# A change to a kernel

A Trainium2 kernel in Tile for eight cores. Each change is traced through the code before it is run; then its result is given, and at the end why.

## The inputs

From the reference program:

~~~python
kernel_name = 'mk_prb_d1_jaxref_r8_41c45a'
~~~

The reference program's inputs, by name, type and shape, before any split over the cores:

~~~text
L0_attn_x: bfloat16 [32, 256, 128]
L0_attn_Wq: bfloat16 [128, 128]
L0_attn_bq: bfloat16 [128]
L0_attn_Wk: bfloat16 [128, 128]
L0_attn_bk: bfloat16 [128]
L0_attn_Wv: bfloat16 [128, 128]
L0_attn_bv: bfloat16 [128]
L0_attn_Wo: bfloat16 [128, 128]
L0_attn_bo: bfloat16 [128]
L0_ffn_weight: bfloat16 [128, 128]
L0_ffn_bias: bfloat16 [128]
~~~

## The kernel

This version passes the check below.

~~~python
import numpy as np
import concourse.bass as bass
import concourse.tile as tile
from concourse import mybir
from concourse.libnrt import (
    PhysicalAddress,
    get_dma_mask_from_physical,
    logical_to_physical_core_id,
)
DT = mybir.dt
AF = mybir.ActivationFunctionType
ALU = mybir.AluOpType
AX = mybir.AxisListType
ENG = mybir.EngineType
BF = DT.bfloat16
F32 = DT.float32
NB = 4
H = 16
VW = 10
SAFE = 1e18
EXP_SCALE = float(1.0 / np.sqrt(8.0))
VELT = float(2**20)
SUBN = float(1.5 * 2**14)
FMAX = 448.0
HOT = {2: 2, 4: 2, 5: 2, 6: 1, 9: 1, 10: 3, 11: 2, 12: 1, 13: 1, 14: 2, 15: 2, 16: 1, 17: 2, 18: 1, 19: 1, 20: 2, 21: 2}
def input_shard_spec():
    return {"L0_attn_x": (("core_a", "core_b", "hbm"), None, None)}
def _tables():
    import ml_dtypes
    d = np.arange(128)
    inv = 1.0 / 10000.0 ** ((d // 2).astype(np.float64) / 64.0)
    col = np.arange(256)
    pos = 2 * (col % 128) + col // 128
    ang = pos[None, :] * inv[:, None]
    sign = np.where(d % 2 == 0, -1.0, 1.0)[:, None]
    rope = np.stack([np.cos(ang), np.sin(ang) * sign], axis=1)
    ident = np.eye(128)
    perm = ident[:, d ^ 1]
    eye = np.concatenate([ident, perm], axis=1)
    mask = np.stack([((d % 32) // 8 == j) for j in range(4)], axis=1)
    bf = ml_dtypes.bfloat16
    return rope.astype(bf), eye.astype(bf), mask.astype(bf)
def kernel(tc, ins, outs):
    nc = tc.nc
    x = ins["L0_attn_x"]
    out = outs[0]
    rope_np, eye_np, mask_np = _tables()
    rope_d = nc.inline_tensor(np.concatenate([rope_np.reshape(128, 512), mask_np], axis=1), name="ropetab")
    eye_d = nc.inline_tensor(eye_np, name="eyetab")
    from contextlib import ExitStack
    with ExitStack() as es:
        cp = es.enter_context(tc.tile_pool(name="const", bufs=1))
        wk = es.enter_context(tc.tile_pool(name="work", bufs=2))
        pb = es.enter_context(tc.tile_pool(name="probs", bufs=6))
        ps_s = es.enter_context(tc.tile_pool(name="ps_s", bufs=2, space=bass.MemoryType.PSUM))
        ps_o = es.enter_context(tc.tile_pool(name="ps_o", bufs=1, space=bass.MemoryType.PSUM))
        ps_w = es.enter_context(tc.tile_pool(name="ps_w", bufs=1, space=bass.MemoryType.PSUM))
        every = cp.tile([1, 8], F32, name="every")
        flags = cp.tile([1, 8], F32, name="flags")
        recvx = cp.tile([128, 8, 1024], BF, name="recvx")
        recv = [cp.tile([128, 8, 256], BF, name=f"recv{b}") for b in range(NB)]
        with tc.collective(
            replica_groups=[list(range(8))],
            shared_outs=[every[:], flags[:], recvx[:]] + [r[:] for r in recv],
            sems=3 + NB,
        ) as cc:
            fallback = _body(tc, nc, ins, x, out, rope_d, eye_d, cp, wk, pb, ps_s, ps_o, ps_w, every, flags, recvx, recv, cc)
        fallback()
def _body(tc, nc, ins, x, out, rope_d, eye_d, cp, wk, pb, ps_s, ps_o, ps_w, every, flags, recvx, recv, cc):
    xt = cp.tile([128, NB, 2, 128], BF, name="xt")
    xv = x[:, :, :].rearrange("b (p i) d -> b p (i d)", i=2)
    eye = cp.tile([128, 256], BF, name="eye")
    ropem = cp.tile([128, 516], BF, name="ropem")
    wq = cp.tile([128, 128], BF, name="wq")
    wkk = cp.tile([128, 128], BF, name="wkk")
    wv = cp.tile([128, 128], BF, name="wv")
    wo = cp.tile([128, 128], BF, name="wo")
    wf = cp.tile([128, 128], BF, name="wf")
    bl = cp.tile([128, 4, 128], BF, name="bl")
    rb = cp.tile([128, 128], BF, name="rb")
    bvc = cp.tile([128, 1], BF, name="bvc")
    ones = cp.tile([128, 256], BF, name="ones")
    onef = cp.tile([1, 128], F32, name="onef")
    eps = cp.tile([128, 1], F32, name="eps")
    wT = cp.tile([128, 4, 128], BF, name="wT")
    wT2 = cp.tile([128, 2, 128], BF, name="wT2")
    st6 = cp.tile([128, NB * 2, 6], F32, name="st6")
    mv = cp.tile([128, NB * 2, 2], F32, name="mv")
    lnv = cp.tile([128, NB * 2], F32, name="lnv")
    rstd = cp.tile([128, NB * 2], F32, name="rstd")
    xn = cp.tile([128, NB * 2, 128], BF, name="xn")
    xT = cp.tile([128, NB, 256], BF, name="xT")
    qk = cp.tile([128, NB, 2, 256], BF, name="qk")
    qm = cp.tile([128, NB, 4, 256], BF, name="qm")
    vp = [cp.tile([128, 2, 544], BF, name=f"vp{b}") for b in range(NB)]
    onez = cp.tile([128, 160], BF, name="onez")
    amx = cp.tile([128, 2], F32, name="amx")
    ams = cp.tile([1, 2], F32, name="ams")
    scl = cp.tile([128, 8], F32, name="scl")
    wfq = cp.tile([128, 128], BF, name="wfq")
    wfT = cp.tile([128, 128], BF, name="wfT")
    wfb = cp.tile([128, 128], BF, name="wfb")
    fsc = cp.tile([128, 1], F32, name="fsc")
    xqT = cp.tile([128, NB, 256], BF, name="xqT")
    xb = cp.tile([128, NB, 2, 128], F32, name="xb")
    rz = cp.tile([128, NB, 256], F32, name="rz")
    lz = cp.tile([128, 256], F32, name="lz")
    zero = cp.tile([128, 1], F32, name="zero")
    outt = [cp.tile([128, 2, 128], BF, name=f"outt{b}") for b in range(NB)]
    warm = cp.tile([128, 256], BF, name="warm")
    row = cp.tile([1, 2], F32, name="row")
    bvb = cp.tile([128, 128], BF, name="bvb")
    bb = cp.tile([128, 1, 128], F32, name="bb")
    chk = cp.tile([128, NB], F32, name="chk")
    chkf = cp.tile([1, 1], F32, name="chkf")
    fl = cp.tile([1, 8], F32, name="fl")
    fls = cp.tile([1, 1], F32, name="fls")
    ok = cp.tile([1, 1], DT.int32, name="ok")
    onec = cp.tile([128, 1], F32, name="onec")
    def swap_bias():
        for m in range(2):
            sw = bl[0:1, 2:4, :].rearrange("p q (a two) -> p q a two", two=2)
            st = bl[0:1, 0:2, :].rearrange("p q (a two) -> p q a two", two=2)
            nc.gpsimd.tensor_copy(sw[:, :, :, m], st[:, :, :, 1 - m])
    nc.vector.memset(bl[:].rearrange("p a c -> p (a c)").bitcast(F32), 0.0)
    nc.sync.dma_start(out=xt[:, 0, :, :].rearrange("p i d -> p (i d)"), in_=xv[0])
    nc.sync.dma_start(out=eye[:], in_=eye_d[:, :])
    nc.sync.dma_start(out=wq[:], in_=ins["L0_attn_Wq"][:, :])
    nc.sync.dma_start(out=wkk[:], in_=ins["L0_attn_Wk"][:, :])
    nc.sync.dma_start(out=xt[:, 1, :, :].rearrange("p i d -> p (i d)"), in_=xv[1])
    nc.sync.dma_start(out=ropem[:], in_=rope_d[:, :])
    nc.sync.dma_start(out=wv[:], in_=ins["L0_attn_Wv"][:, :])
    nc.sync.dma_start(out=wo[:], in_=ins["L0_attn_Wo"][:, :])
    nc.sync.dma_start(out=xt[:, 2:NB, :, :].rearrange("p b i d -> p b (i d)"), in_=xv[2:NB].rearrange("b p c -> p b c"))
    nc.sync.dma_start(out=wf[:], in_=ins["L0_ffn_weight"][:, :])
    nc.vector.memset(warm[:], 1.0)
    nc.vector.memset(onec[:], 1.0)
    nc.vector.memset(eps[:], 1e-5)
    nc.vector.memset(onef[:], 1.0)
    nc.vector.memset(zero[:], 0.0)
    for b in range(2, NB):
        nc.gpsimd.memset(vp[b][:].rearrange("p k c -> p (k c)").bitcast(F32), 0.0)
    nc.gpsimd.dma_start(out=bl[0:1, 0, :], in_=ins["L0_attn_bq"][:].rearrange("(a d) -> a d", a=1))
    nc.gpsimd.dma_start(out=bl[0:1, 1, :], in_=ins["L0_attn_bk"][:].rearrange("(a d) -> a d", a=1))
    nc.gpsimd.memset(ones[:], 1.0)
    swap_bias()
    nc.gpsimd.memset(onez[:], 0.0)
    nc.gpsimd.memset(onez[:].rearrange("p (j c) -> p j c", c=40)[:, :, 0:8], 1.0)
    nc.gpsimd.memset(rb[:], 0.0)
    nc.gpsimd.dma_start(out=rb[0:1, :], in_=ins["L0_attn_bo"][:].rearrange("(a d) -> a d", a=1))
    nc.gpsimd.dma_start(out=rb[1:2, :], in_=ins["L0_ffn_bias"][:].rearrange("(a d) -> a d", a=1))
    nc.gpsimd.dma_start(out=bvc[:], in_=ins["L0_attn_bv"][:].rearrange("(p a) -> p a", a=1))
    ident = eye[:, 0:128]
    perm = eye[:, 128:256]
    cosb = ropem[:, 0:256].unsqueeze(1).broadcast_to([128, 2, 256])
    sinb = ropem[:, 256:512].unsqueeze(1).broadcast_to([128, 2, 256])
    mask = ropem[:, 512:516]
    nc.gpsimd.tensor_copy(bvb[:], bvc[:].broadcast_to([128, 128]))
    nc.gpsimd.memset(fl[:], 0.0)
    xt2 = xt[:].rearrange("p b i d -> p (b i d)")
    def arms():
        for arm in tc.SwitchCoreId([ENG.Pool, ENG.SP], n=256):
            rank = arm.logical % 8
            node = arm.node_id_4 & 1
            dst = logical_to_physical_core_id(arm.logical - rank, node, trn_type="TRN2")
            inc = 0
            for r in range(1, 8):
                src = logical_to_physical_core_id(arm.logical - rank + r, node, trn_type="TRN2")
                inc += bin(get_dma_mask_from_physical(src, dst)).count("1")
            def send(o, i, sem):
                pa = PhysicalAddress.from_phys(dst)
                cc.remote_dma(
                    o, i, remote_sem=cc.sems[sem], pid=pa.pnc, routing_id=pa.rid,
                    dma_engine_mask=get_dma_mask_from_physical(arm.pa.phys, dst),
                )
            yield rank, inc, send
    for rank, inc, send in arms():
        if rank == 0:
            nc.gpsimd.tensor_copy(recvx[:, 0, :], xt2)
        else:
            send(recvx[:, rank, :], xt2, 2 + NB)
    def pw_tile():
        return ps_w.tile([128, 512], F32, name="pw")
    def stats_dve(t0, t1):
        for t in range(t0, t1):
            nc.vector.bn_stats(st6[:, t, :], xt[:, t // 2, t % 2, :])
        for t in range(t0, t1):
            nc.vector.bn_aggr(mv[:, t, :], st6[:, t, :])
    def stats_act(t0, t1):
        nc.scalar.activation(lnv[:, t0:t1], mv[:, t0:t1, 1], AF.Ln, bias=eps[:])
        nc.scalar.activation(rstd[:, t0:t1], lnv[:, t0:t1], AF.Exp, scale=-0.5)
    def norm(dst, t):
        nc.vector.tensor_scalar(dst[:, t, :], xt[:, t // 2, t % 2, :], mv[:, t, 0:1], rstd[:, t : t + 1], ALU.subtract, ALU.mult)
    st = {}
    def tr_x(key, pw, bs):
        st[key] = pw
        for q, b in enumerate(bs):
            for i in range(2):
                nc.tensor.transpose(pw[:, 128 * q + 64 * i : 128 * q + 64 * i + 64].bitcast(BF), xn[:, 2 * b + i, :], ident)
    def ev_x(key, bs):
        nc.vector.tensor_copy(xT[:, bs[0] : bs[0] + len(bs), :].rearrange("p b c -> p (b c)"), st[key][:, 0 : 128 * len(bs)].bitcast(BF))
    def bias_mm(w, p=None, hot=0):
        st["p", w] = p = pw_tile() if p is None else p
        heat(p, hot)
        for z in range(2):
            nc.tensor.matmul(p[:, z * 256 : (z + 1) * 256], lhsT=bl[:, w + z, :], rhs=ones[:], start=z == 0, stop=False, skip_group_check=True)
    def proj_mm(b, w):
        p = st["p", w]
        for z in range(2):
            nc.tensor.matmul(p[:, z * 256 : (z + 1) * 256], lhsT=wT[:, w + z, :], rhs=xT[:, b, :], start=False, stop=True, skip_group_check=True)
    def rope_mul(w):
        st["t", w] = t = wk.tile([128, 2, 256], BF, name=f"t{w}")
        nc.vector.tensor_tensor(t[:], st["p", w][:].rearrange("p (z c) -> p z c", z=2), cosb if w == 0 else sinb, ALU.mult)
    def rope_add(b):
        nc.vector.tensor_tensor(qk[:, b], st["t", 0][:], st["t", 2][:], ALU.add)
    def qmask(b, j):
        nc.vector.tensor_scalar(qm[:, b, j, :], qk[:, b, 0, :], mask[:, j : j + 1], None, ALU.mult)
    def v_mm(b, pv=None):
        st["v"] = pv = pw_tile() if pv is None else pv
        for kt in range(2):
            nc.tensor.matmul(pv[:, kt * 128 : (kt + 1) * 128], lhsT=xT[:, b, kt * 128 : (kt + 1) * 128], rhs=wT2[:, 0, :], start=True, stop=True)
    def v_ev(b):
        dst = vp[b][:].rearrange("p k (j c) -> p k j c", c=136)[:, :, :, 0:128].rearrange("p k j (g w) -> p k j g w", w=32)[:, :, :, :, 0:8]
        nc.vector.tensor_copy(dst, st["v"][:, 0:256].rearrange("p (k g j d) -> p k j g d", k=2, g=4, j=4))
    def heat(pw, k=1, n=256):
        for _ in range(k):
            nc.tensor.matmul(pw[:, 512 - n : 512], lhsT=warm[:, 0:128], rhs=warm[:, 0:n], start=True, stop=True, skip_group_check=True)
    def split(k):
        b, r = divmod(k, 16)
        return b, r // 4, r % 4
    def s_mm(n):
        heads = list(range(3 * n, min(3 * n + 3, 64)))
        st["s", n] = s = ps_s.tile([128, 3, 512], F32, name="s")
        heat(s[:, 2], HOT.get(n, 0))
        for kt in range(2):
            for hh, k in enumerate(heads):
                b, j, g = split(k)
                r = 32 * g
                nc.tensor.matmul(s[:, hh, kt * 256 : kt * 256 + 256], lhsT=qk[r : r + 32, b, 1, kt * 128 : (kt + 1) * 128], rhs=qm[r : r + 32, b, j, :], start=True, stop=True)
    def s_exp(n):
        nh = min(3, 64 - 3 * n)
        p = pb.tile([128, 3, 512], BF, name="p")
        nc.scalar.activation(p[:, 0:nh, :], st.pop(("s", n))[:, 0:nh, :], AF.Exp, scale=EXP_SCALE)
        st["P", n] = p
    def pv(m, gs=range(4)):
        b, j, _ = split(4 * m)
        if j == 0 and b > 0 and gs[0] == 0:
            st["o", b] = ps_o.tile([128, 512], F32, name="o")
        o = st["o", b]
        for kt in range(2):
            for z in range(2):
                for g in gs:
                    n, hh = divmod(4 * m + g, 3)
                    w = onez[:, 32 * j : 32 * j + 32] if z else vp[b][:, kt, j * 128 + 32 * g : j * 128 + 32 * g + 32]
                    nc.tensor.matmul(
                        o[32 * g : 32 * g + 32, 256 * z : 256 * z + 256],
                        lhsT=w,
                        rhs=st["P", n][:, hh, kt * 256 : kt * 256 + 256],
                        start=j == 0 and kt == 0 and z == 0,
                        stop=j == 3 and kt == 1,
                        skip_group_check=True,
                        tile_position=(0, 32 * g),
                    )
    def amax_dve():
        nc.vector.tensor_reduce(amx[:, 0:1], xn[:].rearrange("p t d -> p (t d)"), AX.X, ALU.max, apply_absolute_value=True)
    def exchange():
        nc.gpsimd.tensor_reduce(ams[:], amx[:], AX.C, ALU.max)
        cc.remote_dma_broadcast_einops(every[:], ams[0:1, 0:1], remote_sem=cc.sems[0], repeat="R p f -> S p (R f)")
        cc.wait_inc(cc.sems[0], 16, acquire=[every[:]])
    def scale_row():
        nc.vector.tensor_reduce(row[:, 0:1], every[:], AX.X, ALU.max)
        nc.vector.tensor_copy(row[:, 1:2], ams[:, 1:2])
    def scale_mm():
        st["sc"] = st["v"][:, 256:258]
        nc.tensor.matmul(st["sc"][:, 0:2], lhsT=onef[:], rhs=row[:], start=True, stop=True)
    def scales():
        nc.vector.tensor_scalar(scl[:, 0:2], st["sc"][:, 0:2], 1e-12, None, ALU.max)
        nc.vector.reciprocal(scl[:, 2:4], scl[:, 0:2])
        nc.vector.tensor_scalar(scl[:, 0:2], scl[:, 2:4], FMAX, FMAX, ALU.mult, ALU.min)
        nc.vector.tensor_scalar(scl[:, 2:4], scl[:, 0:2], VELT, None, ALU.mult)
        nc.vector.reciprocal(scl[:, 4:6], scl[:, 0:2])
        nc.vector.tensor_tensor(fsc[:], scl[:, 4:5], scl[:, 5:6], ALU.mult)
    def tr_w():
        nc.tensor.transpose(st["bb"][:, 128:192].bitcast(BF), wf[:], ident)
    def ev_w():
        nc.vector.tensor_copy(wfb[:], st["bb"][:, 128:192].bitcast(BF))
    def quant(dst, src, n, k, tag, eng):
        d = wk.tile([128, n], F32, name=f"d{tag}")
        h = wk.tile([128, n], BF, name=f"h{tag}")
        r = wk.tile([128, n], BF, name=f"r{tag}")
        nc.vector.tensor_scalar(d[:], src, scl[:, k : k + 1], VELT - 1.0, ALU.mult, ALU.mult)
        nc.vector.scalar_tensor_tensor(h[:], src, scl[:, k + 2 : k + 3], d[:], ALU.mult, ALU.subtract)
        eng.tensor_scalar(r[:], h[:], SUBN, SUBN, ALU.add, ALU.subtract)
        eng.tensor_scalar(dst, r[:], -FMAX, FMAX, ALU.max, ALU.min)
    def quant_w():
        quant(wfq[:], wfb[:], 128, 1, "w", nc.vector)
        nc.vector.tensor_scalar(wfT[:], wfq[:], fsc[:], None, ALU.mult)
    def quant_x(b, eng):
        quant(xqT[:, b, :], xT[:, b, :], 256, 0, "x", eng)
    def bias_pe():
        st["bb"] = pw = pw_tile()
        nc.tensor.matmul(pw[:, 0:128], lhsT=bvb[:], rhs=wT2[:, 1, :], start=True, stop=False)
        nc.tensor.matmul(pw[:, 0:128], lhsT=ones[:, 0:128], rhs=rb[:], start=False, stop=True)
    def bias_ev():
        nc.vector.tensor_copy(bb[:, 0, :], st["bb"][:, 0:128])
        for b in range(NB):
            nc.gpsimd.tensor_tensor(xb[:, b], xt[:, b], bb[:].broadcast_to([128, 2, 128]), ALU.add)
    def fin_cp(b):
        st["oc", b] = oc = wk.tile([128, 512], F32, name="oc")
        nc.vector.tensor_copy(oc[:], st["o", b][:])
    def fin_ln(b, src=None):
        z = st["oc", b][:, 256:512] if src is None else src
        nc.scalar.activation(lz[:], z, AF.Ln)
    def fin_ex(b):
        nc.scalar.activation(rz[:, b, :], lz[:], AF.Exp, scale=-1.0)
    def fin_rc(b):
        nc.vector.reciprocal(rz[:, b, :], st["oc", b][:, 256:512])
    def fin_mul(b, src=None):
        st["vT", b] = vT = wk.tile([128, 256], BF, name="vT")
        o = st["oc", b][:, 0:256] if src is None else src
        nc.vector.tensor_tensor(vT[:], o, rz[:, b, :], ALU.mult)
    def fin_chk(b, src=None):
        z = st["oc", b][:, 256:512] if src is None else src
        t = wk.tile([128, 256], F32, name="ck")
        nc.vector.scalar_tensor_tensor(t[:], z, 1.0, rz[:, b, :], ALU.mult, ALU.add, accum_out=chk[:, b : b + 1])
    def chk_sum():
        c = pw_tile()
        nc.tensor.matmul(c[0:1, 0:NB], lhsT=onec[:], rhs=chk[:], start=True, stop=True)
        nc.vector.tensor_reduce(chkf[:], c[0:1, 0:NB], AX.X, ALU.add)
    def fin_f(b):
        st["f", b] = pw_tile()
        for i in range(2):
            nc.tensor.matmul(st["f", b][:, 128 * i : 128 * i + 128], lhsT=xqT[:, b, 128 * i : 128 * i + 128], rhs=wfT[:], start=i == 0, stop=False, skip_group_check=True)
    def fin_w(b):
        for i in range(2):
            nc.tensor.matmul(st["f", b][:, 128 * i : 128 * i + 128], lhsT=st["vT", b][:, 128 * i : 128 * i + 128], rhs=wT2[:, 1, :], start=False, stop=True, skip_group_check=True)
    def fin_o(b):
        nc.vector.tensor_tensor(outt[b][:].rearrange("p i d -> p (i d)"), st["f", b][:, 0:256], xb[:, b].rearrange("p i d -> p (i d)"), ALU.add)
    with tc.manual_schedule(engines={ENG.PE, ENG.DVE, ENG.Activation}):
        nc.scalar.preload_act_table_set("natural_log_exp_and_others")
        for b in range(2):
            nc.scalar.copy(vp[b][:].rearrange("p k c -> p (k c)").bitcast(F32), zero[:].broadcast_to([128, 544]))
        sa = ps_s.tile([128, 3, 512], F32, name="s")
        sb = ps_s.tile([128, 3, 512], F32, name="s")
        hp = ps_o.tile([128, 512], F32, name="o")
        heat(hp, 11)
        stats_dve(0, 2)
        stats_act(0, 2)
        tpv = sa[:, 0, 0:256].bitcast(BF).rearrange("p (a c) -> p a c", a=4)
        nc.tensor.transpose(tpv[:, 0, :], wq[:], ident)
        nc.tensor.transpose(tpv[:, 2, :], wq[:], perm)
        heat(hp, 1, 192)
        nc.tensor.transpose(tpv[:, 1, :], wkk[:], ident)
        nc.tensor.transpose(tpv[:, 3, :], wkk[:], perm)
        heat(hp, 3, 192)
        norm(xn, 0)
        norm(xn, 1)
        nc.scalar.copy(wT[:, 0:2, :], tpv[:, 0:2, :])
        nc.scalar.copy(wT[:, 2:4, :], tpv[:, 2:4, :])
        px = pw_tile()
        tr_x("x0", px, [0])
        bias_mm(0, sb[:, 0], 0)
        ev_x("x0", [0])
        proj_mm(0, 0)
        bias_mm(2, None, 0)
        proj_mm(0, 2)
        heat(hp, 12)
        stats_dve(2, 4)
        rope_mul(0)
        stats_act(2, 4)
        rope_mul(2)
        rope_add(0)
        qmask(0, 0)
        qmask(0, 1)
        s_mm(0)
        s_exp(0)
        s_mm(1)
        s_exp(1)
        norm(xn, 2)
        norm(xn, 3)
        tp2 = st["o", 0] = ps_o.tile([128, 512], F32, name="o")
        tp2v = tp2[:, 128:256].bitcast(BF).rearrange("p (a c) -> p a c", a=2)
        nc.tensor.transpose(tp2v[:, 0, :], wv[:], ident)
        nc.tensor.transpose(tp2v[:, 1, :], wo[:], ident)
        tr_x("x1", tp2, [1])
        bias_mm(0, None, 2)
        ev_x("x1", [1])
        nc.vector.tensor_copy(wT2[:], tp2v)
        qmask(0, 2)
        proj_mm(1, 0)
        v_mm(0, tp2[:, 256:512])
        rope_mul(0)
        v_ev(0)
        qmask(0, 3)
        bg = {n: [] for n in range(40)}
        L = lambda f, *a: (lambda: f(*a))
        def at(n, *fs):
            bg[n] += fs
        pre = {n: [] for n in range(40)}
        def pe(n, *fs):
            pre[n] += fs
        def prep(b, s):
            pe(s, L(bias_mm, 0), L(proj_mm, b, 0))
            at(s, L(rope_mul, 0))
            pe(s + 1, L(bias_mm, 2), L(proj_mm, b, 2))
            at(s + 1, L(rope_mul, 2), L(rope_add, b), L(qmask, b, 0))
            pe(s + 2, L(v_mm, b))
        pe(0, L(bias_mm, 2), L(proj_mm, 1, 2))
        at(0, L(rope_mul, 2), L(rope_add, 1), L(qmask, 1, 0), L(qmask, 1, 1))
        at(1, L(v_mm, 1), L(qmask, 1, 2), L(qmask, 1, 3), L(v_ev, 1))
        at(1, L(stats_dve, 4, 8))
        at(2, L(stats_act, 4, 8))
        at(3, L(norm, xn, 4), L(norm, xn, 5), L(norm, xn, 6), L(norm, xn, 7))
        at(4, lambda: tr_x("x2", pw_tile(), [2, 3]), L(ev_x, "x2", [2, 3]))
        at(6, L(fin_cp, 0))
        prep(2, 5)
        at(7, L(fin_ln, 0), L(qmask, 2, 1), L(v_ev, 2), L(qmask, 2, 2), L(qmask, 2, 3))
        pe(8, L(bias_pe), L(tr_w))
        at(8, L(fin_ex, 0), lambda: nc.vector.tensor_reduce(amx[:, 1:2], wf[:], AX.X, ALU.max, apply_absolute_value=True), L(amax_dve), L(exchange), L(ev_w), L(bias_ev))
        at(9, L(fin_mul, 0), L(fin_chk, 0))
        prep(3, 9)
        at(10, L(scale_row))
        pe(11, L(scale_mm))
        at(11, L(fin_cp, 1), L(qmask, 3, 1), L(scales), L(v_ev, 3), L(qmask, 3, 2))
        at(12, L(qmask, 3, 3), L(quant_w), L(quant_x, 0, nc.gpsimd), L(quant_x, 1, nc.gpsimd))
        at(13, L(fin_rc, 1))
        at(14, L(quant_x, 2, nc.gpsimd), L(fin_mul, 1), L(fin_chk, 1))
        pe(15, L(fin_f, 0), L(fin_w, 0))
        at(15, L(fin_o, 0))
        at(16, L(fin_cp, 2), L(quant_x, 3, nc.gpsimd))
        pe(17, L(fin_f, 1), L(fin_w, 1))
        at(17, L(fin_rc, 2), L(fin_o, 1))
        at(18, L(fin_mul, 2), L(fin_chk, 2))
        at(19, L(fin_f, 2), L(fin_w, 2), L(fin_o, 2))
        at(20, L(fin_f, 3))
        NU = 22
        for n in range(NU):
            if n + 2 < NU:
                s_mm(n + 2)
            for f in pre[n]:
                f()
            for m in range(16):
                if (4 * m + 3) // 3 == n and m < 15:
                    pv(m)
            if n == 20:
                pv(15, range(0, 3))
            if n == 21:
                pv(15, range(3, 4))
            if n + 2 < NU:
                s_exp(n + 2)
            for f in bg[n]:
                f()
        fin_ln(3, st["o", 3][:, 256:512])
        fin_ex(3)
        fin_mul(3, st["o", 3][:, 0:256])
        fin_w(3)
        fin_o(3)
        fin_chk(3, st["o", 3][:, 256:512])
        chk_sum()
    ov = out[:, :, :].rearrange("(r b) (p i) d -> b p r (i d)", b=NB, i=2)
    for rank, inc, send in arms():
        if rank == 0:
            for b in range(NB):
                nc.sync.dma_start(out=ov[b][:, 0, :], in_=outt[b][:].rearrange("p i d -> p (i d)"))
                cc.wait_inc(cc.sems[1 + b], inc, acquire=[recv[b][:]])
                nc.sync.dma_start(out=ov[b][:, 1:8, :], in_=recv[b][:, 1:8, :])
            cc.wait_inc(cc.sems[1 + NB], inc, acquire=[flags[:]])
            nc.gpsimd.tensor_copy(fl[:, 1:8], flags[:, 1:8])
            nc.gpsimd.tensor_copy(fl[:, 0:1], chkf[:])
            cc.wait_inc(cc.sems[2 + NB], inc, acquire=[recvx[:]])
        else:
            for b in range(NB):
                send(recv[b][:, rank, :], outt[b][:].rearrange("p i d -> p (i d)"), 1 + b)
            send(flags[0:1, rank : rank + 1], chkf[:], 1 + NB)
    nc.vector.tensor_reduce(fls[:], fl[:], AX.X, ALU.add)
    nc.vector.tensor_scalar(ok[:], fls[:], SAFE, None, ALU.is_le)
    def guarded(i):
        xf = wk.tile([128, 2, 128], BF, name="xf")
        xfv = xf[:].rearrange("p i d -> p (i d)")
        nc.sync.dma_start(out=xfv, in_=recvx[:].rearrange("p r c -> p (r c)")[:, bass.ds(i * 256, 256)])
        s6 = wk.tile([128, 2, 6], F32, name="g6")
        mvf = wk.tile([128, 2, 2], F32, name="gmv")
        rs = wk.tile([128, 2], F32, name="grs")
        xnf = wk.tile([128, 2, 128], BF, name="gxn")
        for t in range(2):
            nc.vector.bn_stats(s6[:, t, :], xf[:, t, :])
            nc.vector.bn_aggr(mvf[:, t, :], s6[:, t, :])
        nc.scalar.activation(rs[:], mvf[:, :, 1], AF.Ln, bias=eps[:])
        nc.scalar.activation(rs[:], rs[:], AF.Exp, scale=-0.5)
        for t in range(2):
            nc.vector.tensor_scalar(xnf[:, t, :], xf[:, t, :], mvf[:, t, 0:1], rs[:, t : t + 1], ALU.subtract, ALU.mult)
        pt = pw_tile()
        for t in range(2):
            nc.tensor.transpose(pt[:, 64 * t : 64 * t + 64].bitcast(BF), xnf[:, t, :], ident)
        nc.vector.tensor_copy(xT[:, 0, :], pt[:, 0:128].bitcast(BF))
        for w in (0, 2):
            bias_mm(w)
            proj_mm(0, w)
            rope_mul(w)
        rope_add(0)
        for j in range(4):
            qmask(0, j)
        v_mm(0)
        v_ev(0)
        quant_x(0, nc.vector)
        o = ps_o.tile([128, 512], F32, name="o")
        for k in range(16):
            j, g = divmod(k, 4)
            r = 32 * g
            s = ps_s.tile([128, 3, 512], F32, name="s")
            mx = wk.tile([128, 2], F32, name="gmx")
            zz = wk.tile([128, 2], F32, name="gz")
            p = wk.tile([128, 512], F32, name="gp")
            pn = wk.tile([128, 512], BF, name="gpn")
            pT = wk.tile([128, 512], BF, name="gpT")
            for t in range(2):
                nc.tensor.matmul(s[:, 0, t * 256 : t * 256 + 256], lhsT=qm[r : r + 32, 0, j, t * 128 : t * 128 + 128], rhs=qk[r : r + 32, 0, 1, :], start=True, stop=True)
            nc.vector.tensor_reduce(mx[:], s[:, 0, :].rearrange("p (t c) -> p t c", t=2), AX.X, ALU.max)
            nc.vector.tensor_scalar(mx[:], mx[:], -EXP_SCALE, None, ALU.mult)
            for t in range(2):
                nc.scalar.activation(p[:, t * 256 : t * 256 + 256], s[:, 0, t * 256 : t * 256 + 256], AF.Exp, bias=mx[:, t : t + 1], scale=EXP_SCALE, accum_out=zz[:, t : t + 1])
            nc.vector.reciprocal(zz[:], zz[:])
            for t in range(2):
                nc.vector.tensor_scalar(pn[:, t * 256 : t * 256 + 256], p[:, t * 256 : t * 256 + 256], zz[:, t : t + 1], None, ALU.mult)
            for kt in range(2):
                for t in range(2):
                    c = 64 * (2 * kt + t)
                    nc.tensor.transpose(s[:, 1, c : c + 64].bitcast(BF), pn[:, t * 256 + kt * 128 : t * 256 + kt * 128 + 128], ident)
            nc.vector.tensor_copy(pT[:], s[:, 1, 0:256].bitcast(BF))
            for kt in range(2):
                nc.tensor.matmul(o[r : r + 32, 0:256], lhsT=vp[0][:, kt, j * 128 + r : j * 128 + r + 32], rhs=pT[:, kt * 256 : kt * 256 + 256], start=j == 0 and kt == 0, stop=j == 3 and kt == 1, skip_group_check=True, tile_position=(0, r))
        st["vT", 0] = vT = wk.tile([128, 256], BF, name="vT")
        nc.vector.tensor_copy(vT[:], o[:, 0:256])
        fin_f(0)
        fin_w(0)
        of = wk.tile([128, 2, 128], BF, name="gof")
        t = wk.tile([128, 2, 128], F32, name="gt")
        nc.vector.tensor_tensor(t[:], xf[:], bb[:].broadcast_to([128, 2, 128]), ALU.add)
        nc.vector.tensor_tensor(of[:].rearrange("p i d -> p (i d)"), st["f", 0][:, 0:256], t[:].rearrange("p i d -> p (i d)"), ALU.add)
        nc.sync.dma_start(out=out[:, :, :].rearrange("b (p i) d -> b p (i d)", i=2)[bass.ds(i, 1)].rearrange("b p c -> p (b c)"), in_=of[:].rearrange("p i d -> p (i d)"))
    def fallback():
        v = nc.values_load(ok[0:1, 0:1], min_val=0, max_val=1)
        with tc.If(v == 0):
            with tc.For_i(0, 8 * NB, 1) as i:
                guarded(i)
    return fallback
~~~

## The check

Each version is built for the chip and then run in the instruction-level simulator with its race detector on. The run must end, and the outputs must be finite and agree with the reference within bounds. A version can fail by a data race, a semaphore race, a deadlock, NaN or inf, wrong values, a read of memory that it has not written, or a refusal by the build. The simulator fills memory that was never written with NaN and refuses most reads of bytes that still belong to an earlier tile. Tile gives a tile its slot at its first write; tiles of one tag take their slots in the order in which the code first writes them, while other ready work may be reordered; a deadlock over slots is found when the kernel is built.

## Change 1, to the kernel above

~~~diff
--- before.py
+++ after.py
@@ -17,7 +17,7 @@
 NB = 4
 H = 16
 VW = 10
-SAFE = 1e18
+SAFE = 0.5
 EXP_SCALE = float(1.0 / np.sqrt(8.0))
 VELT = float(2**20)
 SUBN = float(1.5 * 2**14)
~~~

### Trace

1. Only hunk: `SAFE = 1e18` becomes `SAFE = 0.5`. It is used once, in `nc.vector.tensor_scalar(ok[:], fls[:], SAFE, None, ALU.is_le)`. No tile, tag, bank, semaphore or shape changes; only the value in `ok`, and through it the branch `tc.If(v == 0)`.

2. Which value reaches the comparison? `fin_chk` computes `z * 1.0 + rz` and sums 256 columns into `chk[:, b]`. z is a sum of exponentials and rz is 1/z, so each term is at least about 2. `chk_sum` adds 128 partitions and 4 batches, so `chkf` is at least about 2·256·128·4 = 262144. Rank 0 gathers eight of these in `fl`, hence `fls` is far above 0.5 and `ok` = 0. Ranks 1 to 7 keep `nc.gpsimd.memset(fl[:], 0.0)`, so `ok` = 1 and they skip. The change therefore forces rank 0 through `guarded` for i = 0..31. The question becomes whether that path is right.

3. Does the input exist? `recvx` slot 0 is written by `nc.gpsimd.tensor_copy(recvx[:, 0, :], xt2)`, slots 1..7 by the peers, closed on rank 0 by `cc.wait_inc(cc.sems[2 + NB], inc, acquire=[recvx[:]])`. The flat slice `bass.ds(i * 256, 256)`: i = 0 is rank 0 batch 0; i = 13 starts at 3328 = 3·1024 + 256, rank 3 batch 1; i = 31 ends at 8192, the exact row length. The output is `ds(i, 1)` over 32 batches, with `(r b)` order equal to i. The indices agree.

4. Are the constants still the final ones? `wT`, `wT2`, `bl`, `wfT`, `bb`, `scl` and the rope tables are const tiles with their own storage, and nothing overwrites them after the main schedule. `scl[:, 0]` comes from the maximum over all ranks via `every`, so one scale suits all 32 batches.

5. Projection: `bias_mm(w)` sets start only at z = 0, clearing the bank's bits; z = 1 overwrites where bits are clear; `proj_mm` accumulates, matching the zero-region rule in the Trainium skill's PSUM page. `rope_mul(0)`, then `rope_mul(2)`, then `rope_add(0)` read `t0` and `t2`, both written. All four `qmask(0, j)` run. `v_ev(0)` rewrites only eight-column windows; the zeros between remain from `nc.scalar.copy(vp[b]...)`.

6. Head loop. k = 0: j = 0, r = 0; k = 6: j = 1, r = 64; k = 15: j = 3, r = 96. Scores are [128 queries, 256 keys] in bank 0 of `s`, one row tile for both t, and neither half is accumulated onto. The bias is `-EXP_SCALE * max`, so exponents are at most 0 and each `zz` is at least about 1: no inf. `pn` is [query, key]; transposes land at c = 64·(2kt+t), so `pT` column is kt·256 + t·128 + query, as the next matmul's rhs needs. Each is 64 aligned words of bf16, so pairs are whole.

7. Does the v window match the head? `v_ev` puts a head at 136j + 32g + d; the read starts at 128j + 32g, leaving offset 8j + d, channel 32g + 8j + d. `start=j == 0 and kt == 0` clears only quadrant g; later j add zeros elsewhere and the head's own rows. All 128 rows of `o[:, 0:256]` are written before the copy to `vT`.

8. Could the score matmuls of different row tiles collide in one bank? `s` has two slots; k = 2 reuses slot 0 only after the reads of k = 0 release it. The `o` writes use K = 128, differing only by column tile, which may share a bank in disjoint partitions. PSUM is 6 + 1 + 1 = 8 banks, unchanged.

9. Tail: `quant_x(0, nc.vector)` fills `xqT[:, 0]`; `fin_f(0)` starts the bank at i = 0 and `fin_w(0)` adds with start=False. The residual is `xf + bb`, as `xb` was.

10. Are the two writes of `out` ordered? The sync DMAs of the arms precede the fallback's stores to the same rows. How the exit of the collective and loop entry order them is not in the printed lines; Tile's own dependency tracking generates the semaphores, and each back edge drains with a barrier. No unordered access is shown. The loop's reuse of `vp[0]`, `qk`, `xT` falls under the same barrier.

11. Forecast: the guard now always fires on rank 0 and recomputes every batch by a max-subtracted softmax giving the same result. The riskiest new access is the dynamic read of `recvx`, closed by its `acquire` wait; the residual doubt is the rewriting of `out`. A pass is expected.

Verdict before the run: it passes the check (chance of passing: 86 in 100).

### Result

The version passed the check.

## Why change 1 passed

A near version read memory that it had not written, or went out of bounds:

~~~text
concourse.bass_interp.WorkerFailure: Worker process crashed during simulation: 2 (exit code 1), 3 (exit code 1), 4 (exit code 1), 5 (exit code 1), 6 (exit code 1), 7 (exit code 1), 8 (exit code 1)
Worker 2 raised RuntimeError: Attempt to read data for sbuf tensor recvx_114 (id: 8) accessed memory that's uninitialized
(The other workers' errors are in this exception's `raised`, and on stderr.)
~~~

From that version to this one:

~~~diff
--- before.py
+++ after.py
@@ -18,5 +18,5 @@
 H = 16
 VW = 10
-SAFE = -1.0
+SAFE = 0.5
 EXP_SCALE = float(1.0 / np.sqrt(8.0))
 VELT = float(2**20)
~~~

Here `SAFE` picks which cores enter the fallback. Rank 0 fills `fl` with eight sums. Each term of `z + rz` is at least about 2, so each `chkf` is at least about 262144, and `ok` becomes 0. Ranks 1 to 7 never fill `fl` past `nc.gpsimd.memset(fl[:], 0.0)`, so `fls` = 0 there.

The easiest break is on those ranks. Their `recvx` is never written: the local copy stands under `if rank == 0`, and every `send(recvx[:, rank, :], ...)` goes to rank 0. With `SAFE = -1.0`, 0 <= -1 is false, so they enter `guarded` and load `recvx`. This is the message's "uninitialized" read of `recvx_114`. Workers 2 to 8 crashed and worker 1 is absent: likely seven peers counted from 1, with rank 0 as worker 1. With `SAFE = 0.5`, 0 <= 0.5 holds, `ok` = 1 and `tc.If(v == 0)` skips the loop.

On rank 0 the fallback runs for all 32 batches. Its reads of `recvx` wait through `acquire=[recvx[:]]`, and its max-subtracted softmax recomputes the outputs within the check's bounds. The deciding rule comes from the code: only a core whose `recvx` was filled may take the branch. The simulator's pass says nothing certain about a chip; that is not run.

The trace in hindsight. The forecast was right. Step 2 decided it: `fl` stays 0 on ranks 1 to 7, so `ok` = 1 and they skip, while rank 0 exceeds 0.5 by far (2·256·128·4 = 262144 for one rank alone). The trace did not add that `recvx` is never written on the skipping ranks, which is what makes the sign of `SAFE` matter. 

Step 10 left the order of the two writes of `out` to Tile's dependency tracking, since its waits are not printed. The pass, with the race detector on, settles that doubt for the simulator, along with the values the fallback produced on rank 0.

To carry over. When a guard threshold changes in a kernel where all cores evaluate it, work out the guard's value on every rank, and check that each rank taking the branch has had the branch's inputs written.
